# A change to a kernel

A Trainium2 kernel in raw Bass. Each change is traced through the code before it is run; then its result is given, and at the end why.

## The inputs

The reference program's inputs, by name, type and shape:

~~~text
L0_attn_x: float32 [8, 512, 512]
L0_attn_w_attn: float32 [512, 1536]
L0_attn_b_attn: float32 [1536]
L0_attn_w_proj: float32 [512, 512]
L0_attn_b_proj: float32 [512]
L0_ffn_w_fc: float32 [2048, 512]
L0_ffn_w_proj: float32 [512, 2048]
~~~

## The kernel

This version passes the check below. Parts that the changes do not touch are left out, as marked.

~~~python
import numpy as np
from contextlib import ExitStack
import concourse.bass as bass
from concourse import mybir
BATCHES, T, E, HEADS = 8, 512, 512, 16
HD = E // HEADS
F = 4 * E
PARTS = 128
TB = T // PARTS
EC = E // PARTS
FC = F // PARTS
VW = 2 * HD + 1
THETA = 10000.0
W_UP = 16.0
S_UP = W_UP * W_UP
ROW_UP = 2.0 ** 15
P_LIFT = 12 * float(np.log(2.0))
BIAS_UP = 16.0
ATTN_SCALE = float(E) ** -0.5
PROJ_K = ATTN_SCALE / S_UP
P_UP = 1.0 / (PROJ_K * BIAS_UP)
EPS_LN, EPS_BIT = 1e-5, 1e-6
NEG = -1.0e30
QK_AT = {1: (0, 0), 2: (0, 1), 3: (1, 0), 4: (1, 1), 7: (2, 0), 8: (2, 1), 11: (3, 0), 12: (3, 1)}
DOWN_AT = {0: [(1, 0)], 5: [(1, 1), (1, 2)], 6: [(1, 3)], 9: [(2, 0), (2, 1)], 10: [(2, 2), (2, 3)],
           13: [(3, 0), (3, 1)], 14: [(3, 2), (3, 3)]}
FINAL_AT = {8: 1, 12: 2}
SQUARES_AT = 6
FINISH_AT = {6: 0, 9: 1, 13: 2}
FIRST_MAX = {8: 0, 11: 1}
PAIRS = FC // 2
PAIRS_BEFORE = PAIRS // 2
MAGNITUDE_AT = {4: 3, 7: 0, 8: 1, 11: 2}
PIECE_ORDER = tuple(MAGNITUDE_AT.values())
PAIR_AT = {0: 4, 2: 5, 5: 6, 7: 7}
PAIR2_AT = {h: PAIRS + h - 4 for h in range(4, 4 + PAIRS)}
STEP_MAX = {8: 0, 9: 1, 10: 2, 11: 3, 12: 4, 13: 5}
EARLY = len(STEP_MAX)
MAX_AT = {0: 6, 2: 7, 3: 8, 5: 9, 7: 10, 8: 11, 9: 12, 10: 13, 11: 14, 12: 15}
SHIFT_AT = 14
X_AT = {8: 0, 10: 1, 12: 2, 15: 3}
X_NORM_AT = 6
CONSTS = 13
def scores_in_general(h, nxt):
    return not nxt and h % 2 == 1 and h < HEADS
def general_plan(prev, here, nxt, setup):
    uses = []
    for u in range(FC):
        uses += [("shift", 0)] if here and u == SHIFT_AT else []
        uses += [("up", u)] if prev else []
        uses += [("xT", X_AT[u])] if nxt and u in X_AT else []
    if nxt and not here:
        uses += [("v", tb) for tb in range(TB)]
    for h in range(HEADS):
        uses += [("qk", QK_AT[h])] if nxt and h in QK_AT else []
        uses += [("next max", 3 * STEP_MAX[h] + i) for i in range(3)] if here and nxt and h in STEP_MAX else []
        uses += [("scores", 3 * (h + 1) + i) for i in range(3)] if here and not nxt and scores_in_general(h + 1, nxt) else []
    if here:
        for name, n in (("v", 0), ("oT", 0), ("oT", 1), ("oT", 2), ("oT", 3), ("v", 1), ("x2T", 0), ("v", 2), ("x2T", 1), ("v", 3),
                        ("x2T", 2), ("x2T", 3)):
            if name != "v" or nxt:
                uses.append((name, n))
    return {name: k for k, name in enumerate(uses)}
N_FIRST = len(general_plan(False, False, True, False))
N_SETUP = len(general_plan(False, True, True, True))
N_USUAL = len(general_plan(True, True, True, False))
N_NO_NEXT = len(general_plan(True, True, False, False))
AFTER_O = N_USUAL - 1 - general_plan(True, True, True, False)["oT", 3]
def score_plan(here, nxt):
    uses = [("max", h) for h in range(EARLY, HEADS)] + [("scores", 0)] if here else []
    for h in range(HEADS):
        if here and h + 1 < HEADS and not scores_in_general(h + 1, nxt):
            uses.append(("scores", h + 1))
    if nxt and not here:
        uses += [("next max", h) for h in range(EARLY)]
    return {use: 3 * k for k, use in enumerate(uses)}
def score_base(j):
    return 0 if isinstance(j, int) and j < 0 else 3 * EARLY + 3 * (2 * HEADS - len(STEP_MAX)) * j
def general_base(j):
    if isinstance(j, int) and j <= 0:
        return 0 if j < 0 else N_FIRST
    if isinstance(j, int) and j == BATCHES:
        return N_FIRST + N_SETUP + N_USUAL * (BATCHES - 2) + N_NO_NEXT
    return N_USUAL * j + (N_FIRST + N_SETUP - N_USUAL)
def general_bank(j, k):
    at = general_base(j) if isinstance(j, int) else N_FIRST + N_SETUP
    return (at + k) % 3
assert len(FIRST_MAX) + PAIRS_BEFORE == EARLY
def need(eng, semaphore, count):
    if not isinstance(count, int) or count > 0:
        eng.wait_ge(semaphore, count)
def build(nc, x, w_attn, b_attn, b_v, w_proj, b_proj, w_fc, w_down, rope, out):
    f32, f16, bf16 = mybir.dt.float32, mybir.dt.float16, mybir.dt.bfloat16
    ALU = mybir.AluOpType
    ACT = mybir.ActivationFunctionType
    AX = mybir.AxisListType
    HI, LO = 0, 1
    x_v = x.rearrange("(r p) e -> p r e", p=PARTS)
    out_v = out.rearrange("(r p) e -> r p e", p=PARTS)
    with ExitStack() as ctx:
        def sb(name, shape, dt):
            return ctx.enter_context(nc.sbuf_tensor(name, shape, dt))
        def sem(name):
            return ctx.enter_context(nc.semaphore(name))
        wa = sb("wa", [PARTS, 2, EC, 3 * E], f16)
        wp = sb("wp", [PARTS, 2, EC, E], f16)
        t1T = sb("t1T", [PARTS, EC, F], f16)
        t2T = sb("t2T", [PARTS, FC, E], f16)
        c_sum = sb("c_sum", [PARTS, E], f32)
        qk_bias = sb("qk_bias", [PARTS, 2 * EC], f32)
        p_bias = sb("p_bias", [PARTS, E], f16)
        lift = sb("lift", [PARTS, PARTS], f16)
        ones16 = sb("ones16", [PARTS, PARTS], f16)
        ones32 = sb("ones32", [PARTS, PARTS], f32)
        ident32 = sb("ident32", [PARTS, PARTS], f32)
        ident16 = sb("ident16", [PARTS, PARTS], f16)
        identb = sb("identb", [PARTS, PARTS], bf16)
        mask_b = sb("mask_b", [PARTS, PARTS], bf16)
        mask_rows = sb("mask_rows", [PARTS, T], f32)
        mhalf = sb("mhalf", [PARTS, TB], f32)
        qk = sb("qk", [PARTS, 2, HEADS, T], f16)
        v_sb = sb("v_sb", [PARTS, TB, HEADS, VW], f16)
        qkn = sb("qkn", [PARTS, 2, 4, T], f16)
        hT = sb("hT", [PARTS, 2, FC, T], f16)
        xT = sb("xT", [PARTS, 2, EC, T], f16)
        x2T = sb("x2T", [PARTS, 2, EC, T], f16)
        xo = sb("xo", [PARTS, TB, E], f32)
        xn = sb("xn", [PARTS, 2, E], f32)
        x1 = sb("x1", [PARTS, TB, E], f32)
        probs = sb("probs", [PARTS, 2, 2, 1280], f16)
        acc = sb("acc", [PARTS, T], f32)
        acc_add = sb("acc_add", [PARTS, T], f32)
        oA = sb("oA", [PARTS, 2, TB, HD], f32)
        r_sum = sb("r_sum", [PARTS, 2, TB], f32)
        mx = sb("mx", [PARTS, PARTS], f32)
        m_f = sb("m_f", [HEADS * TB, PARTS], f32)
        m_half = sb("m_half", [HEADS * TB, 2, PARTS], f16)
        bn = sb("bn", [PARTS, 4, TB, 6], f32)
        mv = sb("mv", [PARTS, 4, TB, 2], f32)
        veps = sb("veps", [PARTS, 4, TB], f32)
        negm = sb("negm", [PARTS, 4, TB], f32)
        rstd = sb("rstd", [PARTS, 4, TB], f32)
        shift = sb("shift", [PARTS, 4, TB], f32)
# ... lines 144 to 155 left out
        PIECES = EC
# ... lines 157 to 176 left out
        score = [ctx.enter_context(nc.psum_tensor(f"score{i}", [PARTS, 512], f32)) for i in range(3)]
        gen = [ctx.enter_context(nc.psum_tensor(f"gen{i}", [PARTS, 512], f32)) for i in range(3)]
        pv = ctx.enter_context(nc.psum_tensor("pv", [PARTS, 512], f32))
        down = ctx.enter_context(nc.psum_tensor("down", [PARTS, 512], f32))
        y_banks = (*score, pv)
        SQ_STEPS = 3 * FC
        H_SUM, H_SQ = 264, 268
# ... lines 184 to 220 left out
        def block_at(s, tb):
            if s == tb:
                return PARTS * s
            return 512 + (PARTS * (tb - 1) if s == 0 else 384 if s == 2 else 512 + PARTS * (tb - 2))
        SCORE_W = (512, 512, 256)
# ... lines 226 to 228 left out
        def run(eng, iteration):
            for j, *what in first:
                iteration(j, *what)
            for j in range(2, BATCHES - 1):
                iteration(j, *usual)
            for j, *what in last:
                iteration(j, *what)
# ... lines 236 to 269 left out
                def load_down(i):
                    sp.wait_ge(tern_ready, FC // PIECES * (i + 1))
                    sp.dma_start(stage[:, len_piece * i:len_piece * (i + 1)], w_down[PARTS * i:PARTS * (i + 1), :]
                                 ).then_inc(wdown_in[i], 16)
# ... lines 274 to 283 left out
                def store(tb):
                    row = TB * (j - 1) + tb if isinstance(j, int) else sp.snap(TB * (j - 1) + tb)
                    sp.wait_ge(out_ready, TB * (j - 1) + tb + 1)
                    sp.dma_start(out_v[bass.ds(row, 1), :, :].rearrange("r p e -> p (r e)"), xn[:, tb % 2, :]
                                 ).then_inc(stored[tb % 2], 16)
# ... lines 289 to 317 left out
        def _(pe):
            pe.wait_ge(consts, CONSTS)
            pe.wait_ge(ident_copy, 3)
            def bias_columns():
                pe.wait_ge(bias_step, 2)
                for i in range(2 * EC):
                    mm = nc.tensor.matmul(down[:, i:i + 1], b_r1[:, PARTS * i:PARTS * (i + 1)], ones32[0:1, 0:1],
                                          start=True, stop=True)
                mm.then_inc(bias_cols, 1)
            def value_bias_projected():
                pe.wait_ge(wp_in, 16)
                pe.wait_ge(p_step, 1)
                pe.wait_ge(w_ready, 1)
                for c in range(EC):
                    mm = nc.tensor.matmul(down[0:33, :], vb_cols[:, c, :], x1[:, c, :], start=(c == 0),
                                          stop=(c == EC - 1))
                mm.then_inc(v_proj, 1)
            def gamma_total(m):
                pe.wait_ge(g_step, 5 * m + 1)
                if m:
                    pe.wait_ge(sign_drained, PAIRS)
                nc.tensor.matmul(down[:, m:m + 1], ones32[:, :], gt[:, m:m + 1], start=True, stop=True
                                 ).then_inc(g_total, 1)
# ... lines 341 to 350 left out
            def iteration(j, prev, here, nxt, setup):
                G, g0 = general_plan(prev, here, nxt, setup), general_base(j)
                S, s0 = score_plan(here, nxt), score_base(j)
                def claim(name, n):
                    k = G[name, n]
                    need(pe, g_drained, g0 + k - 2)
                    return gen[general_bank(j, k)]
                def drained(name, n):
                    pe.wait_ge(g_drained, g0 + G[name, n] + 1)
                def claim_score(use, i):
                    need(pe, s_drained, s0 + S[use] + i - 2)
                    return score[i]
                def turn(bank, block):
                    for c in range(EC):
                        mm = nc.tensor.transpose(bank[:, PARTS * c:PARTS * (c + 1)], block(c), ident32[:, :])
                    return mm
                def products(bank, pairs, start=True, stop=True):
                    for n, (a, b) in enumerate(pairs):
                        mm = nc.tensor.matmul(bank[:, :], a, b, start=(start and n == 0),
                                              stop=(stop and n == len(pairs) - 1))
                    return mm
                def up(u):
                    bank = claim("up", u)
                    cols = slice(PARTS * u, PARTS * (u + 1))
                    products(bank, [(t1T[:, c, cols], x2T[:, HI, c, :]) for c in range(EC)], stop=False)
                    if u == 0:
                        pe.wait_ge(g_drained, g0)
                    products(bank, [(t1T[:, c, cols], x2T[:, LO, c, :]) for c in range(EC)], start=False
                             ).then_inc(g_full, 1)
                def hidden_sums(u):
                    drained("up", u)
                    for half in (HI, LO):
                        for tb in range(TB):
                            first, final = u == 0 and half == HI, u == FC - 1 and half == LO
                            mm = nc.tensor.matmul(pv[:, H_SUM + tb:H_SUM + tb + 1],
                                                  hT[:, half, u, PARTS * tb:PARTS * (tb + 1)], ones16[:, 0:1],
                                                  start=first and tb == 0, stop=final, skip_group_check=True)
                    if u == FC - 1:
                        mm.then_inc(hsum_full, 1)
                def square_sums():
                    pe.wait_ge(sq_step, SQ_STEPS * j if here else SQ_STEPS * (j - 1) + FC - 1)
                    for tb in range(TB):
                        mm = nc.tensor.matmul(pv[:, H_SQ + tb:H_SQ + tb + 1], acc[:, PARTS * tb:PARTS * (tb + 1)],
                                              ones32[:, 0:1], start=True, stop=True)
                    mm.then_inc(hsq_full, 1)
                def ffn_down(tb, part):
                    if isinstance(j, int) and j == 1 and (tb, part) == (0, 0):
                        pe.wait_ge(c_ready, 1)
                    if part == 0:
                        need(pe, down_drained, TB * (j - 1) + tb)
                    for u in range(4 * part, 4 * part + 4):
                        for half in (HI, LO):
                            mm = nc.tensor.matmul(down[:, :], hT[:, half, u, PARTS * tb:PARTS * (tb + 1)], t2T[:, u, :],
                                                  start=(u == 0 and half == HI), stop=(u == FC - 1 and half == LO))
                    if part == 3:
                        mm.then_inc(down_full, 1)
                def max_pass(u, ahead=0, in_general=False):
                    if u % 4 == 0:
                        pe.wait_ge(stacked[u // 4], 192 * (j + ahead + 1))
                    for i, tbs in enumerate(((3,), (0, 2), (1,))):
                        if in_general:
                            bank = claim("next max", 3 * u + i)
# ... lines 413 to 423 left out
                    def part(bank, at, s, t0, t1, start):
                        return nc.tensor.matmul(bank[:, at:at + t1 - t0], qk[0:98, 1, h, PARTS * s:PARTS * (s + 1)],
                                                qk[0:98, 0, h, t0:t1], start=start, stop=True, skip_group_check=True)
# ... lines 427 to 431 left out
                    def claim_part(i):
                        return claim("scores", 3 * h + i) if in_general else claim_score(("scores", h), i)
# ... lines 434 to 437 left out
                    for s in range(TB):
                        mm = part(bank, PARTS * s, s, PARTS * s, PARTS * (s + 1), False)
                    mm.then_inc(full, 1)
                    bank = claim_part(1)
                    part(bank, 0, 0, PARTS, T, True)
                    part(bank, 384, 2, 3 * PARTS, T, False).then_inc(full, 1)
                    bank = claim_part(2)
                    part(bank, 0, 1, 2 * PARTS, T, True).then_inc(full, 1)
                def weigh(h):
                    if scores_in_general(h, nxt):
                        drained("scores", 3 * h + 2)
                    else:
                        pe.wait_ge(s_drained, s0 + S["scores", h] + 3)
                    need(pe, pv_drained, HEADS * j + h)
                    if prev and here and h == SQUARES_AT:
                        square_sums()
                    for tb in range(TB):
                        for s in range(tb + 1):
                            for half in (HI, LO):
                                at = block_at(s, tb)
                                mm = nc.tensor.matmul(pv[:, VW * tb:VW * (tb + 1)],
                                                      probs[:, h % 2, half, at:at + PARTS], v_sb[:, s, h, :],
                                                      start=(s == 0 and half == HI), stop=(s == tb and half == LO))
                    mm.then_inc(pv_full, 1)
                def x_turn(tb):
                    pe.wait_ge(xn_ready, TB * (j + 1) + tb + 1)
                    bank = claim("xT", tb)
                    turn(bank, lambda c: xn[:, tb % 2, PARTS * c:PARTS * (c + 1)]).then_inc(g_full, 1)
                def values(tb):
                    if not here and tb == 0:
                        drained("xT", 3)
                    bank = claim("v", tb)
                    rows = slice(PARTS * tb, PARTS * (tb + 1))
                    cols = slice(2 * E, 3 * E)
                    products(bank, [(xT[:, a, c, rows], wa[:, b, c, cols]) for c in range(EC)
                                    for a, b in ((HI, HI), (HI, LO), (LO, HI))]
                             ).then_inc(g_full, 1)
                def queries_keys(g, which):
                    if (g, which) == (0, 0) and here:
                        drained("xT", 3)
                    bank = claim("qk", (g, which))
                    cols = slice(E * which + PARTS * g, E * which + PARTS * (g + 1))
                    products(bank, [(wa[:, a, c, cols], xT[:, b, c, :]) for c in range(EC)
                                    for a, b in ((HI, HI), (HI, LO), (LO, HI))]).then_inc(g_full, 1)
                def o_turn(tb):
                    if tb == 0:
                        pe.wait_ge(o_ready, HEADS * (j + 1))
                    bank = claim("oT", tb)
                    turn(bank, lambda c: xo[:, tb, PARTS * c:PARTS * (c + 1)]).then_inc(g_full, 1)
                def project(tb):
                    if setup and tb == 0:
                        pe.wait_ge(w_ready, 3)
                    if tb < 3:
                        pe.wait_ge(s_drained, s0 + S["scores", HEADS - 1 if nxt else HEADS - 2] + tb + 1)
                    else:
                        pe.wait_ge(pv_drained, HEADS * (j + 1))
                    bank = y_banks[tb]
                    products(bank, [(lift[:, :], p_bias[:, :])], stop=False)
                    pe.wait_ge(oT_hi, TB * j + tb + 1)
                    products(bank, [(oT[:, tb % 2, HI, c, :], wp[:, b, c, :]) for c in range(EC) for b in (HI, LO)],
                             start=False, stop=False)
                    drained("oT", tb)
                    products(bank, [(oT[:, tb % 2, LO, c, :], wp[:, HI, c, :]) for c in range(EC)], start=False
                             ).then_inc(y_full, 1)
                def x2_turn(tb):
                    pe.wait_ge(xn2_ready, TB * j + tb + 1)
                    bank = claim("x2T", tb)
                    turn(bank, lambda c: xn[:, tb % 2, PARTS * c:PARTS * (c + 1)]).then_inc(g_full, 1)
                for u in range(FC):
                    if here and u == SHIFT_AT:
                        pe.wait_ge(s_drained, s0 + S["max", HEADS - 1] + 3)
                        bank = claim("shift", 0)
                        nc.tensor.transpose(bank[:, 0:PARTS], mx[:, :], ident32[:, :]).then_inc(g_full, 1)
                    if here and u == 0:
                        max_pass(MAX_AT[0])
                    if prev:
                        if u == 0:
                            pe.wait_ge(x2T_hi, TB * j)
                        up(u)
                        if u >= 2:
                            hidden_sums(u - 2)
                    if here and u and u in MAX_AT:
                        max_pass(MAX_AT[u])
                    if setup and u in PAIR_AT:
                        sign_turn(PAIR_AT[u])
                    if nxt and u in X_AT:
                        x_turn(X_AT[u])
                if prev:
                    ffn_down(0, 0)
                    ffn_down(0, 1)
                    hidden_sums(FC - 2)
                    hidden_sums(FC - 1)
                if here:
                    scores(0)
                if prev:
                    ffn_down(0, 2)
                    ffn_down(0, 3)
                    if not here:
                        square_sums()
                if nxt and not here:
                    pe.wait_ge(w_low, 1)
                    for tb in range(TB):
                        values(tb)
                    pe.wait_ge(w_low, 1 + EC)
                for h in range(HEADS):
                    if nxt and h in QK_AT:
                        queries_keys(*QK_AT[h])
                        if not here and QK_AT[h] == (0, 0):
                            bias_columns()
                        if not here and h in FIRST_MAX:
                            max_pass(FIRST_MAX[h], 1)
                        if not here and QK_AT[h] == (3, 1):
                            gamma_total(0)
                    if nxt and not here and h == 5:
                        value_bias_projected()
                    pieces = DOWN_AT.get(h, ()) if prev else ()
                    if h:
                        for tb, part in pieces:
                            ffn_down(tb, part)
                    if here:
                        if h + 1 < HEADS:
                            scores(h + 1)
                        elif nxt:
                            values(0)
                        if setup and h == 2:
                            gamma_total(1)
                        if nxt and h in STEP_MAX:
                            max_pass(STEP_MAX[h], 1, in_general=True)
                        weigh(h)
                        if setup and h in PAIR2_AT:
                            sign_turn(PAIR2_AT[h])
                    if h == 0 and pieces:
                        ffn_down(*pieces[0])
                if nxt and not here:
                    for pair in range(PAIRS_BEFORE):
                        max_pass(len(FIRST_MAX) + pair, 1)
                        sign_turn(pair)
                if here:
                    o_turn(0)
                    o_turn(1)
                    project(0)
                    o_turn(2)
                    project(1)
                    o_turn(3)
                    project(2)
                    project(3)
                    if setup:
                        pe.wait_ge(sign_drained, 2 * PAIRS)
                        for u in range(FC):
                            mm = nc.tensor.matmul(down[:, :], ones16[:, :], t2T[:, u, :], start=(u == 0),
                                                  stop=(u == FC - 1))
                        mm.then_inc(c_full, 1)
                    if nxt:
                        values(1)
                    x2_turn(0)
                    if nxt:
                        values(2)
                    x2_turn(1)
                    if nxt:
                        values(3)
                    x2_turn(2)
                    x2_turn(3)
            run(pe, iteration)
        @block.scalar
        def _(act):
            def high(out, in_, bias=None, scale=1.0):
                if bias is None:
                    return nc.scalar.activation(out, in_, ACT.Copy, scale=scale)
                return nc.scalar.activation(out, in_, ACT.Identity, bias=bias, scale=scale)
            def iteration(j, prev, here, nxt, setup):
                G, g0 = general_plan(prev, here, nxt, setup), general_base(j)
                S, s0 = score_plan(here, nxt), score_base(j)
                def filled(name, n):
                    k = G[name, n]
                    act.wait_ge(g_full, g0 + k + 1)
                    return gen[general_bank(j, k)]
                def blocks(bank, n=PARTS):
                    return bank[:, :].rearrange("p (c t) -> p c t", t=n)
                def hidden(u):
                    bank = filled("up", u)
                    nc.scalar.activation(hT[:, HI, u, :], bank[:, :], ACT.Gelu, scale=gam[:, 0:1])
                    whole = nc.scalar.activation(bank[:, :], bank[:, :], ACT.Gelu, scale=gam[:, 0:1])
                    if not here:
                        whole.then_inc(gelu_done, 1)
                        if u >= 3:
                            act.wait_ge(sq_step, SQ_STEPS * (j - 1) + u - 2)
                        act.wait_ge(gelu_done, u + 1)
                        whole = nc.scalar.activation(xn[:, u % 2, :] if u else acc[:, :], bank[:, :], ACT.Square)
                    whole.then_inc(h_full, 1)
                def normalise(tb):
                    nc.scalar.activation(xn[:, tb % 2, :], xo[:, tb, :], ACT.Identity, bias=shift[:, LX, tb:tb + 1],
                                         scale=rstd[:, LX, tb:tb + 1]).then_inc(xn_ready, 1)
                def x_turned(tb):
                    high(xT[:, HI, :, PARTS * tb:PARTS * (tb + 1)], blocks(filled("xT", tb))).then_inc(xT_hi, 1)
                def values(tb):
                    bank = filled("v", tb)
                    if here and tb == 0:
                        act.wait_ge(pv_full, HEADS * (j + 1))
                    high(v_sb[:, tb, :, 0:HD], blocks(bank, HD)).then_inc(v_hi, 1)
                def queries_keys(g, which):
                    bank = filled("qk", (g, which))
                    if not here and (g, which) == (0, 0):
                        act.wait_ge(w_ready, 1)
                    if which == 0:
                        need(act, stacked[(g - 2) % 4], 192 * (j + 1 + (1 if g >= 2 else 0)))
                    high(qkn[:, g % 2, 1 + which, :], bank[:, :], bias=qk_bias[:, EC * which + g:EC * which + g + 1]
                         ).then_inc(qk_hi, 1)
                def exponents(h):
                    for i, n in enumerate(SCORE_W):
                        if scores_in_general(h, nxt):
                            bank = filled("scores", 3 * h + i)
                        else:
                            act.wait_ge(s_full, s0 + S["scores", h] + i + 1)
                            bank = score[i]
                        nc.scalar.activation(probs[:, h % 2, HI, 512 * i:512 * i + n], bank[:, 0:n], ACT.Exp,
                                             scale=1.0 / S_UP)
                        nc.scalar.activation(bank[:, 0:n], bank[:, 0:n], ACT.Exp, scale=1.0 / S_UP
                                             ).then_inc(exp_full, 1)
                def final(tb):
                    act.wait_ge(ln_ready[LF], TB * (j - 1) + tb + 1)
                    nc.scalar.activation(xn[:, tb % 2, :], xn[:, tb % 2, :], ACT.Identity, bias=shift[:, LF, tb:tb + 1],
                                         scale=rstd[:, LF, tb:tb + 1]).then_inc(fin_ready, 1)
                def o_turned(tb):
                    high(oT[:, tb % 2, HI, :, :], blocks(filled("oT", tb))).then_inc(oT_hi, 1)
                def normalise_y(tb):
                    act.wait_ge(ln_ready[LP], TB * j + tb + 1)
                    need(act, x1_ready, TB * j + tb - 1)
                    nc.scalar.activation(y_sb[:, tb % 2, :], y_banks[tb][:, :], ACT.Identity,
                                         bias=shift[:, LP, tb:tb + 1], scale=rstd[:, LP, tb:tb + 1]
                                         ).then_inc(y_ready, 1)
                def normalise2(tb):
                    if tb < 2 and prev:
                        act.wait_ge(stored[tb], 16 * 2 * j)
                    act.wait_ge(ln_ready[L1], TB * j + tb + 1)
                    nc.scalar.activation(xn[:, tb % 2, :], x1[:, tb, :], ACT.Identity, bias=shift[:, L1, tb:tb + 1],
                                         scale=rstd[:, L1, tb:tb + 1]).then_inc(xn2_ready, 1)
                def x2_turned(tb):
                    high(x2T[:, HI, :, PARTS * tb:PARTS * (tb + 1)], blocks(filled("x2T", tb))).then_inc(x2T_hi, 1)
# ... lines 676 to 683 left out
                def sign_turned(pair):
# ... lines 685 to 689 left out
                    else:
                        c, half = divmod(pair - PAIRS, 2)
                        dst = t2T[:, 8 * half:8 * half + 8, PARTS * c:PARTS * (c + 1)]
                        src = signs.rearrange("p (c t) -> p c t", t=PARTS)
# ... lines 694 to 723 left out
                for h in range(HEADS):
# ... lines 725 to 738 left out
                    if prev and h in FINISH_AT:
                        final(FINISH_AT[h])
                if nxt and not here:
                    for pair in range(PAIRS_BEFORE):
                        sign_turned(pair)
                if prev and not here:
                    final(3)
                if here:
                    if nxt:
# ... lines 748 to 751 left out
                    if prev:
                        final(3)
                    normalise_y(0)
                    o_turned(3)
# ... lines 756 to 774 left out
        def _(dve):
            V = nc.vector
            def low(out, whole, hi):
                return V.tensor_tensor(out, whole, hi, ALU.subtract)
# ... lines 779 to 782 left out
            def rotation(c):
                cos2 = rope_sb[:, 0:E].unsqueeze(1).to_broadcast([PARTS, 2, E])
                dve.wait_ge(wqk_in[c], 16)
                if c >= 2:
                    dve.wait_ge(w_low, 1 + c - 1)
                V.tensor_tensor(rot1[:, c % 2, :].rearrange("p (a e) -> p a e", a=2),
                                wa_in[:, c, 0:2 * E].rearrange("p (a e) -> p a e", a=2), cos2, ALU.mult
                                ).then_inc(rot_step, 1)
            def rotated_low(c):
                dve.wait_ge(wqk_hi, c + 1)
                V.scalar_tensor_tensor(out=wa[:, LO, c, 0:2 * E], in0=rot1[:, c % 2, :], scalar=W_UP,
                                       in1=wa[:, HI, c, 0:2 * E], op0=ALU.mult, op1=ALU.subtract).then_inc(w_low, 1)
# ... lines 795 to 807 left out
            def biases():
                dve.wait_ge(bias_step, 1)
                dve.wait_ge(rot_cross, 2 * EC + 2)
                V.tensor_tensor(b_r1, b_r1, b_r2, ALU.add).then_inc(bias_step, 1)
            def bias_ready():
                dve.wait_ge(bias_cols, 1)
                V.tensor_scalar(qk_bias[:, :], down[:, 0:2 * EC], W_UP, None, ALU.mult).then_inc(w_ready, 1)
            def projection_weights():
                dve.wait_ge(wp_hi, 1)
                for c in range(EC):
                    last_op = V.scalar_tensor_tensor(out=wp[:, LO, c, :], in0=x1[:, c, :], scalar=W_UP,
                                                     in1=wp[:, HI, c, :], op0=ALU.mult, op1=ALU.subtract)
                last_op.then_inc(w_ready, 1)
            def projection_bias():
                dve.wait_ge(v_proj, 1)
                V.scalar_tensor_tensor(out=pb_in[0:33, :], in0=down[0:33, :], scalar=ATTN_SCALE, in1=pb_in[0:33, :],
                                       op0=ALU.mult, op1=ALU.add).then_inc(p_step, 1)
                dve.wait_ge(p_step, 2)
                V.tensor_scalar(p_bias[:, :], pb_in, P_UP, None, ALU.mult).then_inc(p_step, 1)
                dve.wait_ge(p_step, 3)
                V.scalar_tensor_tensor(out=p_bias[32:33, :], in0=pb_in[32:33, :], scalar=P_UP,
                                       in1=p_bias[32:33, :], op0=ALU.mult, op1=ALU.subtract).then_inc(w_ready, 1)
            def iteration(j, prev, here, nxt, setup):
                G, g0 = general_plan(prev, here, nxt, setup), general_base(j)
                S, s0 = score_plan(here, nxt), score_base(j)
                def bank_of(name, n):
                    return gen[general_bank(j, G[name, n])]
                def blocks(bank, n=PARTS):
                    return bank[:, :].rearrange("p (c t) -> p c t", t=n)
                def magnitude(m):
                    dve.wait_ge(g_sums, PIECES * (m + 1))
                    V.tensor_reduce(gt[:, m:m + 1], gs[:, PIECES * m:PIECES * (m + 1)], AX.X, ALU.add
                                    ).then_inc(g_step, 1)
                def thresholds(m):
                    s0 = 1 + 5 * m
                    dve.wait_ge(g_total, m + 1)
                    V.tensor_scalar(gam[:, m:m + 1], down[:, m:m + 1], 1.0 / (F * E), None, ALU.mult
                                    ).then_inc(g_step, 1)
                    dve.wait_ge(g_step, s0 + 1)
                    V.tensor_scalar(theta[:, m, 0:1], gam[:, m:m + 1], EPS_BIT, 0.5, ALU.add, ALU.mult
                                    ).then_inc(g_step, 1)
                    V.tensor_scalar(theta[:, m, 1:2], gam[:, m:m + 1], EPS_BIT, -0.5, ALU.add, ALU.mult
                                    ).then_inc(g_step, 1)
                    V.tensor_tensor(g_sq[:, m:m + 1], gam[:, m:m + 1], gam[:, m:m + 1], ALU.mult).then_inc(g_step, 1)
                    dve.wait_ge(g_step, s0 + 4)
                    if m == 1:
                        V.reciprocal(g_sq[:, 0:1], g_sq[:, 1:2]).then_inc(g_step, 1)
                        dve.wait_ge(g_step, s0 + 5)
                        V.tensor_scalar(c_fin[:, :], g_sq[:, 0:1], EPS_LN, None, ALU.mult).then_inc(g_step, 1)
                        dve.wait_ge(g_step, s0 + 6)
                def ternary(pair):
                    for k in range(2):
                        m, u = divmod(2 * pair + k, FC)
                        if m == 0 and k == 1:
                            if pair:
# ... lines 863 to 873 left out
                def hidden_low(u):
                    dve.wait_ge(h_full, FC * (j - 1) + u + 1)
                    low(hT[:, LO, u, :], bank_of("up", u)[:, :], hT[:, HI, u, :]).then_inc(g_drained, 1)
                def maxima(u, ahead=0, in_general=False):
# ... lines 878 to 881 left out
                    V.tensor_copy(wait_copy[:, :], mhalf[:, 0:1])
                    for i, tbs in enumerate(((3,), (0, 2), (1,))):
                        bank = bank_of("next max", 3 * u + i) if in_general else score[i]
                        at = 0
# ... lines 886 to 901 left out
                def moments(ln, tb):
                    V.tensor_scalar(negm[:, ln, tb:tb + 1], bn[:, ln, tb, 1:2], bn[:, ln, tb, 4:5], -0.5,
                                    ALU.add, ALU.mult)
                    V.bn_aggr(mv[:, ln, tb, :], bn[:, ln, tb, :]).then_inc(mv_done[ln], 1)
                def terms(ln, tbs, *var_ops):
                    V.tensor_scalar(veps[:, ln, tbs], mv[:, ln, tbs, 1], *var_ops).then_inc(ln_terms[ln], 1)
# ... lines 908 to 916 left out
                def hidden_mean():
                    dve.wait_ge(hsum_full, j)
                    if not here:
                        dve.wait_ge(hsq_full, j)
                    V.tensor_scalar(h_negm[:, :], pv[:, H_SUM:H_SUM + TB], -1.0 / F, None, ALU.mult
                                    ).then_inc(h_step, 1)
                    dve.wait_ge(h_step, 3 * (j - 1) + 1)
                def hidden_variance():
                    if here:
                        dve.wait_ge(pv_full, HEADS * j + SQUARES_AT + 1)
                    dve.wait_ge(hsq_full, j)
                    V.tensor_tensor(h_msq[:, :], h_negm[:, :], h_negm[:, :], ALU.mult).then_inc(h_step, 1)
                    dve.wait_ge(h_step, 3 * (j - 1) + 2)
                    V.scalar_tensor_tensor(out=h_var[:, :], in0=pv[:, H_SQ:H_SQ + TB], scalar=1.0 / F,
                                           in1=h_msq[:, :], op0=ALU.mult, op1=ALU.subtract).then_inc(h_step, 1)
                    dve.wait_ge(h_step, 3 * (j - 1) + 3)
                    V.tensor_scalar(e_fin[:, :], h_var[:, :], EPS_BIT, c_fin[:, 0:1], ALU.add, ALU.mult
                                    ).then_inc(h_terms, 1)
                def final(tb):
                    n = TB * (j - 1) + tb
                    dve.wait_ge(down_full, n + 1)
                    need(dve, stored[tb % 2], 16 * (2 * (j - 1) + tb // 2))
                    V.scalar_tensor_tensor(out=xn[:, tb % 2, :], in0=c_sum[:, :], scalar=h_negm[:, tb:tb + 1],
                                           in1=down[:, :], op0=ALU.mult, op1=ALU.add).then_inc(down_drained, 1)
                def final_moments(tb):
                    n = TB * (j - 1) + tb
                    dve.wait_ge(down_drained, n + 1)
                    V.bn_stats(bn[:, LF, tb, :], xn[:, tb % 2, :]).then_inc(bn_done[LF], 1)
                    dve.wait_ge(bn_done[LF], n + 1)
                    moments(LF, tb)
                def final_terms(tb):
                    n = TB * (j - 1) + tb
                    if tb == 0:
                        dve.wait_ge(h_terms, j)
                    dve.wait_ge(mv_done[LF], n + 1)
                    V.tensor_tensor(veps[:, LF, tb:tb + 1], mv[:, LF, tb, 1:2], e_fin[:, tb:tb + 1], ALU.add
                                    ).then_inc(ln_terms[LF], 1)
                def x_low(tb):
                    dve.wait_ge(xT_hi, TB * (j + 1) + tb + 1)
                    cols = slice(PARTS * tb, PARTS * (tb + 1))
                    low(xT[:, LO, :, cols], blocks(bank_of("xT", tb)), xT[:, HI, :, cols]).then_inc(g_drained, 1)
                def v_low(tb):
                    dve.wait_ge(v_hi, TB * (j + 1) + tb + 1)
                    low(v_sb[:, tb, :, HD + 1:VW], blocks(bank_of("v", tb), HD), v_sb[:, tb, :, 0:HD]
                        ).then_inc(g_drained, 1)
                def qk_low(g, which):
                    dve.wait_ge(qk_hi, 8 * (j + 1) + 2 * g + which + 1)
                    V.scalar_tensor_tensor(out=qkn[:, g % 2, 3 * which, :], in0=bank_of("qk", (g, which))[:, :],
                                           scalar=qk_bias[:, EC * which + g:EC * which + g + 1],
                                           in1=qkn[:, g % 2, 1 + which, :], op0=ALU.add, op1=ALU.subtract
                                           ).then_inc(g_drained, 1)
                def probs_low(h):
                    for i, n in enumerate(SCORE_W):
                        dve.wait_ge(exp_full, 48 * j + 3 * h + i + 1)
                        at = 512 * i
                        in_general = scores_in_general(h, nxt)
                        bank = bank_of("scores", 3 * h + i) if in_general else score[i]
                        low(probs[:, h % 2, LO, at:at + n], bank[:, 0:n], probs[:, h % 2, HI, at:at + n]
                            ).then_inc(g_drained if in_general else s_drained, 1)
                def head_output(h):
                    n = HEADS * j + h
                    dve.wait_ge(pv_full, n + 1)
                    res = pv[:, 0:VW * TB].rearrange("p (b w) -> p b w", b=TB)
                    V.reciprocal(r_sum[:, h % 2, :], res[:, :, HD]).then_inc(o_recip, 1)
                    pairs = bass.AP(pv, 0, [[512, PARTS], [VW, TB], [1, HD], [HD + 1, 2]])
                    V.tensor_reduce(oA[:, h % 2, :, :], pairs, AX.X, ALU.add).then_inc(pv_drained, 1)
                    if h == 0 and nxt:
                        dve.wait_ge(xn_ready, TB * (j + 2))
                    dve.wait_ge(o_recip, n + 1)
                    dve.wait_ge(pv_drained, n + 1)
                    V.tensor_tensor(xo[:, :, HD * h:HD * (h + 1)], oA[:, h % 2, :, :],
                                    r_sum[:, h % 2, :].unsqueeze(2).to_broadcast([PARTS, TB, HD]), ALU.mult
                                    ).then_inc(o_ready, 1)
                def o_low(tb):
                    dve.wait_ge(oT_hi, TB * j + tb + 1)
                    low(oT[:, tb % 2, LO, :, :], blocks(bank_of("oT", tb)), oT[:, tb % 2, HI, :, :]
                        ).then_inc(g_drained, 1)
                def y_moments(tb):
                    n = TB * j + tb
                    dve.wait_ge(y_full, n + 1)
                    V.bn_stats(bn[:, LP, tb, :], y_banks[tb][:, :]).then_inc(bn_done[LP], 1)
                    dve.wait_ge(bn_done[LP], n + 1)
                    moments(LP, tb)
                    dve.wait_ge(mv_done[LP], n + 1)
                    terms(LP, slice(tb, tb + 1), EPS_LN / PROJ_K ** 2, None, ALU.add)
                def first_sum(tb):
                    n = TB * j + tb
                    if tb == 0:
                        dve.wait_ge(xres_in, 16 * (j + 1))
                    dve.wait_ge(y_ready, n + 1)
                    V.tensor_tensor(x1[:, tb, :], y_sb[:, tb % 2, :], xres[:, tb, :], ALU.add).then_inc(x1_ready, 1)
                    dve.wait_ge(x1_ready, n + 1)
                    V.bn_stats(bn[:, L1, tb, :], x1[:, tb, :]).then_inc(bn_done[L1], 1)
                    dve.wait_ge(bn_done[L1], n + 1)
                    moments(L1, tb)
                    dve.wait_ge(mv_done[L1], n + 1)
                    terms(L1, slice(tb, tb + 1), 1.0 + EPS_BIT, EPS_LN * EPS_BIT, ALU.mult, ALU.add)
                def x2_low(tb):
                    dve.wait_ge(x2T_hi, TB * j + tb + 1)
                    cols = slice(PARTS * tb, PARTS * (tb + 1))
                    low(x2T[:, LO, :, cols], blocks(bank_of("x2T", tb)), x2T[:, HI, :, cols]).then_inc(g_drained, 1)
                for u in range(FC):
                    if setup and u in PAIR_AT:
                        ternary(PAIR_AT[u])
                    if here and u in MAX_AT:
                        maxima(MAX_AT[u])
                    if here and u == SHIFT_AT:
                        halve_maxima()
                    if prev:
                        hidden_low(u)
                    if nxt and u < TB:
                        x_moments(u)
                    if nxt and not here and u == X_NORM_AT:
                        rotation(0)
                        rotation(1)
                    if nxt and u in X_AT:
                        x_low(X_AT[u])
                if prev:
                    hidden_mean()
                    if not here:
                        hidden_variance()
                if here:
                    probs_low(0)
                if prev:
                    final(0)
                    final_moments(0)
                    if not here:
                        final_terms(0)
                if nxt and not here:
                    value_weights()
                    for c in range(EC):
                        dve.wait_ge(rot_step, c + 1)
                        dve.wait_ge(rot_cross, 2 * c + 2)
                        V.tensor_tensor(rot1[:, c % 2, :], rot1[:, c % 2, :], rot2[:, c % 2, :], ALU.add
                                        ).then_inc(rot_done, 1)
                        if c >= 1:
                            rotated_low(c - 1)
                            if c + 1 < EC:
                                rotation(c + 1)
                            v_low(c - 1)
                    rotated_low(EC - 1)
                    biases()
                    v_low(TB - 1)
                    bias_ready()
                for h in range(HEADS):
                    if setup and h == 2:
                        magnitude(1)
                    if nxt and h in QK_AT:
                        if not here and QK_AT[h] == (3, 1):
                            magnitude(0)
                        qk_low(*QK_AT[h])
                    if nxt and not here and h in FIRST_MAX:
                        maxima(FIRST_MAX[h], 1)
                    if nxt and not here and h == 3:
                        projection_weights()
                    if nxt and not here and h == 6:
                        projection_bias()
                    if prev and h in FINAL_AT:
                        final(FINAL_AT[h])
                    if prev and here and h == SQUARES_AT:
                        hidden_variance()
                        final_terms(0)
                    if here:
                        if nxt and h in STEP_MAX:
                            maxima(STEP_MAX[h], 1, in_general=True)
                        if h + 1 < HEADS:
                            probs_low(h + 1)
                        head_output(h)
                    if prev and h in FINAL_AT:
                        final_moments(FINAL_AT[h])
                        final_terms(FINAL_AT[h])
                    if setup and h == 2:
                        thresholds(1)
                    if setup and h + 1 in PAIR2_AT:
                        ternary(PAIR2_AT[h + 1])
                if nxt and not here:
                    thresholds(0)
                    dve.wait_ge(k_rows, 16)
                    for pair in range(PAIRS_BEFORE):
                        ternary(pair)
                        maxima(len(FIRST_MAX) + pair, 1)
                if prev and not here:
                    final(3)
                    final_moments(3)
                    final_terms(3)
                if here:
                    if nxt:
                        v_low(0)
                    o_low(0)
                    o_low(1)
                    if prev:
                        final(3)
                        final_moments(3)
                        final_terms(3)
                    y_moments(0)
                    o_low(2)
                    y_moments(1)
                    o_low(3)
                    first_sum(0)
                    y_moments(2)
                    first_sum(1)
                    y_moments(3)
                    first_sum(2)
                    if nxt:
                        v_low(1)
                    x2_low(0)
                    first_sum(3)
                    if nxt:
                        v_low(2)
                    x2_low(1)
                    if nxt:
                        v_low(3)
                    x2_low(2)
                    x2_low(3)
                if setup:
                    dve.wait_ge(c_full, 1)
                    V.tensor_copy(c_sum[:, :], down[:, :]).then_inc(c_ready, 1)
            run(dve, iteration)
        @block.gpsimd
        def _(pool):
            P = nc.gpsimd
            n_const = [0]
            def const(op):
                op.then_inc(consts, 1)
                n_const[0] += 1
            const(P.memset(ident32[:, :], 0.0))
            const(P.memset(mask_rows[:, :], 0.0))
            const(P.memset(m_stage, 0.0))
            const(P.memset(ones16[:, :], 1.0))
            const(P.memset(ones32[:, :], 1.0))
            const(P.memset(lift[:, :], BIAS_UP))
            const(P.memset(mhalf[:, :], -0.5))
            const(P.memset(mx[:, :], 0.0))
            const(P.memset(t16[:, 0, :], ROW_UP))
            const(P.memset(v_sb[:, :, :, HD:HD + 1], 1.0))
            P.memset(row_stage, 0.0).then_inc(rows_zero, 1)
            pool.wait_ge(consts, 3)
            const(P.affine_select(out=ident32[:, :], in_=ident32[:, :], compare_op=ALU.not_equal, fill=1.0, base=0,
                                  pattern=[[-1, PARTS]], channel_multiplier=1))
            const(P.affine_select(out=mask_rows[:, 3 * PARTS:T], in_=mask_rows[:, 3 * PARTS:T], compare_op=ALU.is_ge,
                                  fill=NEG, base=0, pattern=[[-1, PARTS]], channel_multiplier=1))
            const(P.affine_select(out=m_stage, in_=m_stage, compare_op=ALU.is_ge, fill=NEG, base=0,
                                  pattern=[[1, PARTS]], channel_multiplier=-1))
            assert n_const[0] == CONSTS
            def crossed(out, w, n):
                o2 = out.rearrange("p (a e two) -> p a e two", a=2, two=2)
                w2 = w.rearrange("p (a e two) -> p a e two", a=2, two=2)
                s2 = rope_sb[0:n, E:2 * E].rearrange("p (e two) -> p e two", two=2)
                for k in range(2):
                    sin = s2[:, :, k].unsqueeze(1).to_broadcast([n, 2, E // 2])
                    P.tensor_tensor(o2[:, :, :, k], w2[:, :, :, 1 - k], sin, ALU.mult).then_inc(rot_cross, 1)
            def crossed_weights():
                pool.wait_ge(rope_in, 16)
                for c in range(EC):
                    pool.wait_ge(wqk_in[c], 16)
                    if c >= 2:
                        pool.wait_ge(rot_done, c - 1)
                    crossed(rot2[:, c % 2, :], wa_in[:, c, 0:2 * E], PARTS)
                pool.wait_ge(rows_in, 64)
                crossed(b_r2, b_row, 1)
            def iteration(j, prev, here, nxt, setup):
                G, g0 = general_plan(prev, here, nxt, setup), general_base(j)
                S, s0 = score_plan(here, nxt), score_base(j)
                def power(ln, tbs, terms_n, n):
                    pool.wait_ge(ln_terms[ln], terms_n)
                    width = tbs.stop - tbs.start
                    P.tensor_tensor(rstd[:, ln, tbs], veps[:, ln, tbs], mhalf[:, 0:width], ALU.pow
                                    ).then_inc(ln_pow[ln], 1)
                    pool.wait_ge(ln_pow[ln], n)
                    P.tensor_tensor(shift[:, ln, tbs], negm[:, ln, tbs], rstd[:, ln, tbs], ALU.mult
                                    ).then_inc(ln_ready[ln], 1)
                def power1(ln, b, tb):
                    n = TB * b + tb + 1
                    power(ln, slice(tb, tb + 1), n, n)
                def squares(u):
                    if not here:
                        if u:
                            pool.wait_ge(h_full, FC * (j - 1) + u + 1)
                            if u >= 2:
                                pool.wait_ge(sq_step, SQ_STEPS * (j - 1) + u - 1)
                            P.tensor_tensor(acc[:, :], acc[:, :], xn[:, u % 2, :], ALU.add).then_inc(sq_step, 1)
                        return
                    pool.wait_ge(g_drained, g0 + G["up", u] + 1)
                    n = SQ_STEPS * (j - 1) + 3 * u
                    if u:
                        pool.wait_ge(sq_step, n)
# ... lines 1203 to 1209 left out
                def under(n):
                    m, u = divmod(n, FC)
                    if u == 0:
                        pool.wait_ge(g_step, 5 * m + 4)
# ... lines 1214 to 1217 left out
                def finish(tb):
                    n = TB * (j - 1) + tb
                    pool.wait_ge(fin_ready, n + 1)
                    P.tensor_tensor(xn[:, tb % 2, :], xn[:, tb % 2, :], x1[:, tb, :], ALU.add).then_inc(out_ready, 1)
# ... lines 1222 to 1249 left out
def rope_table():
    freqs = (np.float32(THETA) ** (-(np.arange(0, HD, 2, dtype=np.float32) / np.float32(HD)))).astype(np.float32)
    angle = np.outer(np.arange(HEADS, dtype=np.float32), freqs).astype(np.float32)
    cos = np.repeat(np.cos(angle), 2, axis=1).reshape(1, E)
    sin = np.stack([-np.sin(angle), np.sin(angle)], axis=-1).reshape(1, E)
    return np.concatenate([cos, sin], axis=1).astype(np.float32)
def kernel(L0_attn_x, L0_attn_w_attn, L0_attn_b_attn, L0_attn_w_proj, L0_attn_b_proj, L0_ffn_w_fc, L0_ffn_w_proj):
# ... lines 1257 to 1270 left out
    args = [nc.dram_tensor(n, a.shape, mybir.dt.float32, kind="ExternalInput").ap() for n, a in arrays.items()]
    out = nc.dram_tensor("out", (BATCHES * T, E), mybir.dt.float32, kind="ExternalOutput").ap()
# ... lines 1273 to 1276 left out
~~~

## The check

Each version is built for the chip and then run in the instruction-level simulator with its race detector on. The run must end, and the outputs must be finite and agree with the reference within bounds. A version can fail by a data race, a semaphore race, a deadlock, NaN or inf, wrong values, a read of memory that it has not written, or a refusal by the build. The simulator fills memory that was never written with NaN and refuses most reads of bytes that still belong to an earlier tile.

## Change 1, to the kernel above

~~~diff
--- before.py
+++ after.py
@@ -25,6 +25,8 @@
 DOWN_AT = {0: [(1, 0)], 5: [(1, 1), (1, 2)], 6: [(1, 3)], 9: [(2, 0), (2, 1)], 10: [(2, 2), (2, 3)],
            13: [(3, 0), (3, 1)], 14: [(3, 2), (3, 3)]}
 FINAL_AT = {8: 1, 12: 2}
+LAST_DOWN_AT = {h: [(1, h)] if h < 4 else [(2, h - 6)] if h < 10 else [(3, h - 11)] for h in (0, 1, 2, 3, 6, 7, 8, 9, 11, 12, 13, 14)}
+LAST_FINAL_AT = {5: 1, 10: 2}
 SQUARES_AT = 6
 FINISH_AT = {6: 0, 9: 1, 13: 2}
 FIRST_MAX = {8: 0, 11: 1}
@@ -550,7 +552,7 @@
                             gamma_total(0)
                     if nxt and not here and h == 5:
                         value_bias_projected()
-                    pieces = DOWN_AT.get(h, ()) if prev else ()
+                    pieces = (DOWN_AT if nxt or not here else LAST_DOWN_AT).get(h, ()) if prev else ()
                     if h:
                         for tb, part in pieces:
                             ffn_down(tb, part)
@@ -1058,6 +1060,7 @@
                     biases()
                     v_low(TB - 1)
                     bias_ready()
+                final_at = FINAL_AT if nxt or not here else LAST_FINAL_AT
                 for h in range(HEADS):
                     if setup and h == 2:
                         magnitude(1)
@@ -1071,8 +1074,8 @@
                         projection_weights()
                     if nxt and not here and h == 6:
                         projection_bias()
-                    if prev and h in FINAL_AT:
-                        final(FINAL_AT[h])
+                    if prev and h in final_at:
+                        final(final_at[h])
                     if prev and here and h == SQUARES_AT:
                         hidden_variance()
                         final_terms(0)
@@ -1082,9 +1085,9 @@
                         if h + 1 < HEADS:
                             probs_low(h + 1)
                         head_output(h)
-                    if prev and h in FINAL_AT:
-                        final_moments(FINAL_AT[h])
-                        final_terms(FINAL_AT[h])
+                    if prev and h in final_at:
+                        final_moments(final_at[h])
+                        final_terms(final_at[h])
                     if setup and h == 2:
                         thresholds(1)
                     if setup and h + 1 in PAIR2_AT:
~~~

### Trace

1. Hunks in order.
 - Hunk 1 adds `LAST_DOWN_AT` and `LAST_FINAL_AT = {5: 1, 10: 2}`.
 - Hunk 2 (PE) selects `pieces`; it touches PSUM `down`, `hT`, `t2T`, `down_full` and `down_drained`.
 - Hunk 3 (DVE) defines `final_at`.
 - Hunk 4 moves `final`: `down`, `xn[:, tb % 2]`, `h_negm`, `stored`, `down_drained`.
 - Hunk 5 moves `final_moments` and `final_terms`: `bn`, `negm`, `mv`, `veps`, `e_fin`, `bn_done[LF]`, `mv_done[LF]`, `ln_terms[LF]`.

2. Which iterations change? `nxt or not here` is false only with here and no nxt, which is the last attention batch, j = 7 (`BATCHES - 1`, counted by `N_NO_NEXT`). The trailing pass j = 8 has here False and keeps the old tables. j = 0 has prev False, and j = 1 to 6 have nxt True. Only j = 7 changes, with prev True.

3. `LAST_DOWN_AT` expanded:
 - h = 0, 1, 2, 3 give (1,0), (1,1), (1,2), (1,3).
 - h = 6 to 9 give (2,0) to (2,3).
 - h = 11 to 14 give (3,0) to (3,3).

 All twelve parts appear once, in order. `start` falls at u = 0 HI and `stop` at u = 15 LO, so each accumulation group is whole. h = 0 goes through `if h == 0 and pieces`, after `weigh(0)`. The groups use only the `down` bank, and `scores` and `weigh` write other banks. This closes.

4. Can the PE deadlock on `down_drained`? The base for j = 7 is TB * 6 = 24.
 - (1,0) needs 25, from `final(0)` before the head loop.
 - (2,0) at PE h = 6 needs 26, from `final(1)` at DVE h = 5. That waits for `down_full` 26, issued at PE h = 3. Before it DVE only needs heads up to 4 (and `probs_low(5)`), whose scores and weighing PE issues before h = 6.
 - (3,0) at PE h = 11 needs 27, from `final(2)` at DVE h = 10. That waits for `down_full` 27, from (2,3) at PE h = 9.

 No cycle appears among PE and DVE.

5. `xn` slots. `final(1)` at h = 5 waits `stored[1]` >= 16 * 12 = 192, the stores of earlier iterations. `final(2)` waits `stored[0]` >= 16 * 13 = 208, which is the store of block 0. ACT issues `final(0)` at h = 6 by `FINISH_AT`, and `finish(0)` and the store follow. DVE reaches h = 10 later. The placement of `finish` on the Pool queue is in the omitted part of `iteration`; no printed line makes a cycle. The overwrite of `xn` slot 0 is held by the `stored` wait.

6. Order of the DVE work at j = 7.
 - Before the head loop: `hidden_mean()`, `final(0)`, `final_moments(0)`. `final_terms(0)` is skipped, because here is True.
 - h = 5: `final(1)`, `probs_low(6)`, `head_output(5)`, then `final_moments(1)` and `final_terms(1)`.
 - h = 6: `hidden_variance()`, `final_terms(0)`.

 In the old table `FINAL_AT` has 8: 1, so the terms of block 0 came before those of block 1. Now block 1 comes first. Two questions follow: which `e_fin` does block 1 read, and what does `ln_terms[LF]` then count?

7. `e_fin`. `final_terms(1)` computes `veps[:, LF, tb:tb + 1], mv[:, LF, tb, 1:2], e_fin[:, tb:tb + 1]`. Only `if tb == 0: dve.wait_ge(h_terms, j)` waits on `h_terms`. At h = 5 the write of `e_fin` for this pass has not been issued, so the read takes the value of j = 6. Those bytes are written, so there is no NaN. The old write is ordered, since DVE waited `h_terms` >= 6 in the previous `final_terms(0)`. The new write stands later on the same queue. The result is a stale epsilon term for block 1 of this pass.

8. Size of that error. `e_fin` is (h_var + 1e-6) * `EPS_LN` / gamma squared, added to the variance of a sum over 2048 ternary products. For a typical gamma near 0.02 the term is a few hundredths of h_var, against about a thousand times h_var. Using another batch's h_var changes the output by about a millionth. This is a real error, but perhaps too small for the value check to see.

9. `ln_terms[LF]`. Before these terms it stands at 24 for j = 7. `power(ln, tbs, terms_n, n)` opens with `pool.wait_ge(ln_terms[ln], terms_n)`, and `power1` uses n = TB * b + tb + 1. Block 0 of the previous batch, b = 6, waits for 25. Old increments were block 0 -> 25, block 1 -> 26. The new ones are:
 - `final_terms(1)` at h = 5 -> 25;
 - `final_terms(0)` at h = 6 -> 26.

 So Pool's wait for block 0 is met by the increment of block 1.

10. What Pool then reads: `P.tensor_tensor(rstd[:, ln, tbs], veps[:, ln, tbs], mhalf[:, 0:width], ALU.pow)` with tbs = 0:1, which is `veps[:, LF, 0:1]`. Its last completed write is from the previous iteration. DVE's write of the same bytes is issued at h = 6, behind `dve.wait_ge(pv_full, HEADS * j + SQUARES_AT + 1)`, i.e. 119, and three `h_step` increments. Nothing printed orders Pool's read with that write. The overview page of the Trainium skill says engines run in parallel and are ordered only through semaphores; the one semaphore used here has counted the wrong block. This is a cross-engine read/write race on SBUF `veps`.

11. Could another wait cover it? `shift` for block 0 also needs `negm`, written by `moments(LF, 0)` long before. ACT's `final(0)` waits only `ln_ready[LF]` >= 25, which Pool gives after the early pow. The Pool call sites of `power1(LF, ...)` are left out, so a covering wait there cannot be seen. The helper carries only `ln_terms` as its guard. Block 1 waits for 26 and so follows both writes. Blocks 2 and 3 come in order at 27 and 28.

12. Remaining counts. `mv_done[LF]` and `bn_done[LF]` still rise block 0 (25), block 1 (26), since `final_moments(0)` precedes the loop. `h_negm` is ready through `hidden_mean` and its `h_step` wait. `square_sums` in `weigh(6)` writes `pv` and is unaffected by the `down` schedule. No operand shape or memory changes, so the build has nothing new to refuse.

13. Weighing. Two faults come from moving block 1's final work to h = 5, ahead of `SQUARES_AT = 6`. The stale `e_fin` is certain but numerically slight. The swapped `ln_terms[LF]` count frees Pool's read of `veps[:, LF, 0:1]` before DVE's write, and the race detector should name that first. If an omitted Pool wait hid the race, wrong values or an unnoticed error would remain. The forecast is a data race on `veps` in iteration 7.

Verdict before the run: it fails with a data race (chance of passing: 7 in 100).

### Result

The version failed with a data race.

~~~text
RaceCondition: Single-core race (core 0)
WRITE(veps) without proper synchronization with prior op READ(veps) which is Pool instruction #583, but this WRITE is only synchronized with Pool instructions through #582.
Prior Instruction I-19615 :  PL TensorTensor wait:S[ln_terms3]>=25 out=[dt.float32@rstd_set+12:[[16, 128], [1, 1]]] in=[dt.float32@veps_set+12:[[16, 128], [1, 1]], dt.float32@mhalf_set:[[4, 128], [1, 1]]] op=AluOpType.pow  update:S[ln_pow3]++1
Current Instruction I-18062 : DVE TensorTensor wait:S[mv_done3]>=25 out=[dt.float32@veps_set+12:[[16, 128], [1, 1]]] in=[dt.float32@mv_set+25:[[32, 128], [1, 1]], dt.float32@e_fin_set:[[4, 128], [1, 1]]] op=AluOpType.add  update:S[ln_terms3]++1
~~~

## Trying a fix

Steps 9 and 10: Pool #583's `ln_terms3` >= 25 was met by block 1, racing DVE's later `veps_set+12` write, which waits `mv_done3` >= 25. `LAST_FINAL_AT`'s 5 sets it off. Key 6 also cures step 7's stale `e_fin`.

~~~diff
--- before.py
+++ after.py
@@ -27,5 +27,5 @@
 FINAL_AT = {8: 1, 12: 2}
 LAST_DOWN_AT = {h: [(1, h)] if h < 4 else [(2, h - 6)] if h < 10 else [(3, h - 11)] for h in (0, 1, 2, 3, 6, 7, 8, 9, 11, 12, 13, 14)}
-LAST_FINAL_AT = {5: 1, 10: 2}
+LAST_FINAL_AT = {6: 1, 10: 2}
 SQUARES_AT = 6
 FINISH_AT = {6: 0, 9: 1, 13: 2}
~~~

At h = 6 DVE issues `final(1)`, then `hidden_variance` and `final_terms(0)`, and `final_terms(1)` only after `head_output(6)`. Counts 25 and 26 again belong to blocks 0 and 1. PE's (2,0) at h = 6 needs `down_drained` 26, which `final(1)` gives before DVE waits for `weigh(6)`, so no cycle forms. The main risk is `final(2)` at h = 10 waiting `stored[0]` through left-out Pool and SP lines; that cycle looks unlikely. Chance of passing: 89 in 100.

The patched version passed the check.

The run confirms that keys 6 and 10 pass with the whole of `LAST_DOWN_AT` kept; the patched version was not run on a chip. It cures the fault by restoring block order and adds no wait. It gives up one head of the earlier `final(1)`, still two heads ahead of `FINAL_AT`. The forecast's doubt about `stored[0]` rested on left-out lines; no deadlock appeared. The pass does not test the `e_fin` order alone.

## Why change 1 failed

The deciding rule is from the code: a count names a block only if increments come in block order, since `power1` waits for `TB * b + tb + 1`. Before the change, `FINAL_AT = {8: 1, 12: 2}` put block 1's terms after `SQUARES_AT = 6`.

A chip could be harmed (not run): the Trainium skill's overview says engines synchronize only through semaphores, so `rstd` of block 0 could be computed from the previous batch's `veps`.

The trace in hindsight. The forecast was right. Step 9 decided it, with step 10 naming the bytes.

Step 11's doubt about a covering wait at the omitted `power1` call site is settled: the detector found the write unordered with the read. Step 8's size of the error rests on an assumed "gamma near 0.02" and was not run.

The stale `e_fin` read of step 7 follows from the printed order, though the message does not report it. The patched version does not have it, since `hidden_variance()` at h = 6 is issued before `final_terms(1)`, and `final_terms(0)` between them waits for `h_terms`.

Step 5 left the placement of `finish` to omitted lines. The patched version keeps `final(2)` at h = 10 and its run ended, so that placement makes no deadlock there; `final(1)` at h = 5 is no longer part of it.

To carry over. When a change moves one block's work earlier or later in a software pipeline, list the order in which all blocks increment each shared counting semaphore, and check that every waiter's count still stands for its own block. Check also that values guarded by a wait only in block 0, such as `e_fin`, are still produced first.
